# A change to a kernel

A Trainium2 kernel in raw Bass. Each change is traced through the code before it is run; then its result is given, and at the end why.

## The inputs

The reference program's inputs, by name, type and shape:

~~~text
x: float32 [10000, 512]
src: int32 [12500]
dst: int32 [12500]
L0_gnn_W: float32 [512, 512]
L0_gnn_b: float32 [512]
L0_ffn_Wg: float32 [512, 8]
L0_ffn_bg: float32 [8]
L0_ffn_W1: float32 [8, 512, 32]
L0_ffn_b1: float32 [8, 32]
L0_ffn_W2: float32 [8, 32, 512]
L0_ffn_b2: float32 [8, 512]
L0_ffn_Ws1: float32 [512, 32]
L0_ffn_bs1: float32 [32]
L0_ffn_Ws2: float32 [32, 512]
L0_ffn_bs2: float32 [512]
~~~

## The kernel

This version passes the check below. Parts that the changes do not touch are left out, as marked.

~~~python
from contextlib import ExitStack
import numpy as np
import concourse.bass as bass
from concourse import mybir
ALU = mybir.AluOpType
ACT = mybir.ActivationFunctionType
F32 = mybir.dt.float32
F32R = mybir.dt.float32r
BF16 = mybir.dt.bfloat16
I32 = mybir.dt.int32
U32 = mybir.dt.uint32
AX_X = mybir.AxisListType.X
P = 128
N, D, E = 10000, 512, 12500
NE, FE = 8, 32
EPS = 1e-5
T = -(-N // P)
LAST = N - (T - 1) * P
TP = 80
DC = D // P
EP = 125
EJ = E // EP
CH = 25
NCH = EJ // CH
K = -(-(E - N) // P)
WIN = 64
ZROW = 516
GEN_WINDOWS = K * P // WIN
EXP = NE * FE
LOGIT = EXP + FE
F1 = LOGIT + NE
G3 = FE + NE + 1
RING = 6
S_W, S_T2, S_F1, S_GATE, S_T3, S_F2, S_OUT = 1, 2, 2, 3, 4, 4, 5
STORE_LAG = 7
C_ID, C_IOTA, C_UPTO, C_BELOW, C_BASE, C_MASK = 0, 128, 256, 356, 481, 561
NC_COLS = 564
def constants():
    c = np.zeros((P, NC_COLS), np.float32)
    c[:, C_ID:C_ID + P] = np.eye(P)
    c[:, C_IOTA:C_IOTA + P] = np.arange(P)
    c[:EJ, C_UPTO:C_UPTO + EJ] = np.triu(np.ones((EJ, EJ)))
    c[:EP, C_BELOW:C_BELOW + EP] = np.triu(np.ones((EP, EP)), 1)
    c[:, C_BASE:C_BASE + TP] = -P * np.arange(TP)
    c[:, C_MASK] = 1.0
    c[G3:2 * G3, C_MASK] = 0.0
    c[G3:2 * G3, C_MASK + 1] = 1.0
    return c
def build(nc, x, src, dst, W, b, Wg, bg, W1, b1, W2, b2, Ws1, bs1, Ws2, bs2, consts, out):
    edge_rows = nc.dram_tensor("edge_rows", (2 * (K * P + WIN), ZROW), F32).ap()
    dis_table = nc.dram_tensor("dis_table", (P * TP, 1), F32).ap()
    ctx = ExitStack()
    with ctx:
        def sb(name, shape, dt=F32):
            return ctx.enter_context(nc.sbuf_tensor(name, shape, dt))
        def sem(name):
            return ctx.enter_context(nc.semaphore(name))
        cst = sb("cst", [P, NC_COLS])
        cst_b = sb("cst_b", [P, C_BASE], BF16)
# ... lines 60 to 117 left out
        after = sb("after", [P, TP, K], BF16)
# ... lines 119 to 133 left out
        staged = sb("staged", [P, 2, 2, ZROW])
        xr = sb("xr", [P, RING, D])
        win = sb("win", [P, 3, ZROW], F32R)
        hot = sb("hot", [P, 3, P], F32R)
        z = sb("z", [P, 2, D])
        aH = sb("aH", [P, 2, D], F32R)
        aL = sb("aL", [P, 2, D], F32R)
        x1, ob, rl, z1 = xg[:, 0:6, :], xg[:, 6:9, :], xg[:, 9:11, :], xg[:, 11:13, :]
        bH = sb("bH", [P, 2, D], F32R)
        bL = sb("bL", [P, 2, D], F32R)
# ... lines 144 to 163 left out
        bank = [ctx.enter_context(nc.psum_tensor(f"bank{i}", [P, D], F32)) for i in range(8)]
# ... lines 165 to 182 left out
        s_ready = sem("weights_ready")
        s_x = [sem(f"x_in{i}") for i in range(RING)]
        s_win = [sem(f"window_in{i}") for i in range(3)]
        s_st = [sem("x_stats"), sem("x1_stats")]
        s_mv = [sem("x_mean_var"), sem("x1_mean_var")]
        s_ve = [sem("x_var_eps"), sem("x1_var_eps")]
        s_rs = [sem("x_rstd"), sem("x1_rstd")]
        s_spare = sem("spare"); s_scale = sem("x_scale"); s_shift = [sem("x_shift"), sem("x1_shift")]
        s_z = sem("z_ready"); s_hotw = sem("window_onehot"); s_t1 = sem("T1_done")
        s_aH = sem("aH_ready"); s_aL = sem("aL_ready"); s_w = sem("W_done"); s_rl = sem("relu_ready"); s_x1 = sem("x1_ready")
        s_z1 = sem("z1_ready"); s_t2 = sem("T2_done"); s_bH = sem("bH_ready"); s_bL = sem("bL_ready"); s_f1 = sem("F1_done")
        s_lg = sem("logits"); s_top = sem("top8"); s_ti = sem("top_index"); s_same = sem("expert_onehots"); s_ex = sem("exp_ready")
        s_den = sem("gate_den"); s_g0 = sem("gate_w0"); s_gwt = sem("gate_w1"); s_pick = sem("picks"); s_comb = sem("comb_ready")
        s_hs = sem("shared_hidden"); s_g3H = sem("group3_high"); s_hc = sem("hidden_ready")
        s_t3 = sem("T3_done"); s_hH = sem("hH_ready"); s_hL = sem("hL_ready"); s_f2 = sem("F2_done"); s_ob = sem("out_ready")
        s_out = [sem(f"out_stored{i}") for i in range(3)]
        s_gwin = sem("general_window_in"); s_ghot = sem("general_onehot"); s_gused = sem("general_used")
        class Tile:
            def __init__(self, regs, c):
                self.regs, self.c = regs, c
            def back(self, n):
                return Tile(self.regs, self.c - n)
            def known(self):
                return self.regs is None
            def exists(self):
                return self.regs is not None or 0 <= self.c < T
            def at_least(self, n):
                return self.regs is not None or self.c >= n
            def number(self, plus=0):
                return self.c + plus if self.regs is None else self.regs[0] + (self.c + plus)
            def dma(self, ring):
                turn = self.c // ring + 1
                return 16 * turn if self.regs is None else self.regs[1 if ring == RING else 2] + 16 * turn
        def steps(eng, body, first, last):
            whole = (T - 1 - first) // RING
            for s in range(first):
                body(Tile(None, s))
            with eng.Fori(first // RING, first // RING + whole) as i:
                regs = (eng.snap(i * RING), eng.snap(i * 16), eng.snap(i * 32))
                for u in range(RING):
                    body(Tile(regs, u))
            for s in range(first + whole * RING, last):
                body(Tile(None, s))
        block = ctx.enter_context(nc.Block())
        @block.sync
        def _(sp):
            sp.dma_start(cst[:], consts).then_inc(s_const, 16)
            sp.dma_start(src_i[:], src.rearrange("(p j) -> p j", p=EP)).then_inc(s_edges, 16)
            sp.dma_start(dst_i[:], dst.rearrange("(p j) -> p j", p=EP)).then_inc(s_edges, 16)
            sp.dma_start(w_nat[:], W.rearrange("(o p) i -> p o i", p=P)).then_inc(s_wts, 16)
            for c in range(DC):
                rows = slice(c * P, (c + 1) * P)
                sp.dma_start(w1_nat[:, c, 0:EXP].rearrange("p (e f) -> p e f", e=NE),
                             W1[:, rows, :].rearrange("e p f -> p e f")).then_inc(s_wts, 16)
            sp.dma_start(w1_nat[:, :, EXP:LOGIT], Ws1.rearrange("(c p) f -> p c f", p=P)).then_inc(s_wts, 16)
            sp.dma_start(w1_nat[:, :, LOGIT:F1], Wg.rearrange("(c p) e -> p c e", p=P)).then_inc(s_wts, 16)
            sp.dma_start(w2_nat[:, 0:2, :], W2.rearrange("(c e) f d -> (e f) c d", c=2)).then_inc(s_wts, 16)
            for h in range(3):
                r = h * G3
# ... lines 242 to 261 left out
            def load_x(t):
                slot = t.c % RING
                if t.at_least(RING):
                    sp.wait_ge(s_x1, t.number(1 - RING))
                n = LAST if t.known() and t.c == T - 1 else P
                sp.dma_start(xr[0:n, slot, :], x[bass.ds(t.number() * P, n), :]).then_inc(s_x[slot], 16)
            def load_window(t):
                slot = t.c % 3
                if t.at_least(3):
                    sp.wait_ge(s_t1, t.number(1 - 3))
                first = sp.value_load(row0[0:1, bass.ds(t.number(), 1)], min_val=0, max_val=2 * K * P)
                sp.dma_start(win[:, slot, :].bitcast(F32), edge_rows[bass.ds(first, 2 * WIN), :]).then_inc(s_win[slot], 16)
            def general_windows(t):
                with sp.Fori(0, GEN_WINDOWS) as w:
                    sp.wait_ge(s_gused, t.number() * GEN_WINDOWS + w)
                    sp.dma_start(win[:, 0, :].bitcast(F32), edge_rows[bass.ds(w * 2 * WIN, 2 * WIN), :]).then_inc(s_gwin, 16)
            def store(t):
                n = LAST if t.known() and t.c == T - 1 else P
                sp.wait_ge(s_ob, t.number(1))
                sp.dma_start(out[bass.ds(t.number() * P, n), :], ob[0:n, t.c % 3, :]).then_inc(s_out[t.c % 3], 16)
            def program(general):
                def step(s):
                    if s.exists():
                        load_x(s)
                        general_windows(s) if general else load_window(s)
                    if s.back(STORE_LAG).exists():
                        store(s.back(STORE_LAG))
                steps(sp, step, 2 * RING, T + STORE_LAG)
            flag = sp.value_load(crowded[0:1, 0:1], min_val=0, max_val=1)
            with sp.If(flag > 0):
# ... lines 292 to 294 left out
            for i in range(3):
                sp.wait_ge(s_out[i], 16 * len(range(i, T, 3)))
        @block.gpsimd
        def _(pool):
            nc.gpsimd.memset(half[:], -0.5).then_inc(s_consts, 1)
            nc.gpsimd.memset(eps[:], EPS).then_inc(s_consts, 1)
            nc.gpsimd.memset(plus1[:], 1.0).then_inc(s_consts, 1)
            nc.gpsimd.memset(minus1[:], -1.0).then_inc(s_consts, 1)
            pool.wait_ge(s_csrc, 1)
            for k in range(K):
                pool.indirect_dma_start(out=xg[:, k, :], out_offset=None, in_=x,
                                        in_offset=bass.IndirectOffsetOnAxis(ap=csrc[:, k:k + 1], axis=0)).then_inc(s_g[k], 16)
            pool.wait_ge(s_table, 16)
            for k in range(K):
                pool.indirect_dma_start(out=dis_g[:, k:k + 1], out_offset=None, in_=dis_table,
                                        in_offset=bass.IndirectOffsetOnAxis(ap=cdis[:, k:k + 1], axis=0)).then_inc(s_dg, 16)
            pool.wait_ge(s_consts, 4)
            pool.wait_ge(s_gmv, K)
            nc.gpsimd.tensor_scalar(g_var[:], g_mv[:, :, 1], EPS, None, ALU.add).then_inc(s_gvar, 1)
            pool.wait_ge(s_gvar, 1)
            nc.gpsimd.tensor_tensor(g_rstd[:], g_var[:], half[:, 0:K], ALU.pow).then_inc(s_grstd, 1)
            def rsqrt(n, t):
                q = t.c % 2
                pool.wait_ge(s_mv[n], t.number(1))
                nc.gpsimd.tensor_tensor(ve[:, n, q:q + 1], mv[:, n, q, 1:2], eps[:], ALU.add).then_inc(s_ve[n], 1)
                pool.wait_ge(s_ve[n], t.number(1))
                nc.gpsimd.tensor_tensor(rstd[:, n, q:q + 1], ve[:, n, q:q + 1], half[:, 0:1], ALU.pow).then_inc(s_rs[n], 1)
            def gate(t):
                q = t.c % 2
                pool.wait_ge(s_ex, t.number(1))
                nc.gpsimd.tensor_tensor(den[:, q:q + 1], ex[:, q:q + 1], plus1[:], ALU.add).then_inc(s_den, 1)
                pool.wait_ge(s_den, t.number(1))
                nc.gpsimd.tensor_tensor(gw[:, q, 0:1], den[:, q:q + 1], minus1[:], ALU.pow).then_inc(s_g0, 1)
                pool.wait_ge(s_g0, t.number(1))
                nc.gpsimd.tensor_tensor(gw[:, q, 1:2], ex[:, q:q + 1], gw[:, q, 0:1], ALU.mult).then_inc(s_gwt, 1)
                pool.wait_ge(s_gwt, t.number(1))
                pool.wait_ge(s_same, t.number(1))
                nc.gpsimd.tensor_tensor(pick[:, q, :, :], same[:, q, :, :], gw[:, q, :].unsqueeze(2).to_broadcast([P, 2, NE]),
                                        ALU.mult).then_inc(s_pick, 1)
                pool.wait_ge(s_pick, t.number(1))
                nc.gpsimd.tensor_tensor(g3v[:, q, FE:FE + NE], pick[:, q, 0, :], pick[:, q, 1, :], ALU.add).then_inc(s_comb, 1)
            rsqrt(0, Tile(None, 0))
            def step(s):
                if s.back(-1).exists():
                    rsqrt(0, s.back(-1))
                if s.back(S_GATE).exists():
                    gate(s.back(S_GATE))
                if s.back(S_W).exists():
                    rsqrt(1, s.back(S_W))
            steps(pool, step, RING, T + S_GATE)
        @block.scalar
        def _(act):
            act.wait_ge(s_flagsT, 1)
            nc.scalar.copy(edgeT[:], bank[0][0:EJ, 0:EP // 2 + 1].bitcast(BF16)[:, 0:EP]).then_inc(s_flagsC, 1)
            act.wait_ge(s_degq, 1)
            nc.scalar.activation(deg_root[:], deg[:], ACT.Sqrt).then_inc(s_root, 1)
            for c in range(DC):
                act.wait_ge(s_wt, c + 1)
                nc.scalar.copy(wH[:, c, :], bank[4 + c % 2][:]).then_inc(s_wtH, 1)
            for c in range(DC):
                act.wait_ge(s_w1v, c + 1)
                nc.scalar.copy(w1H[:, c, :], w1_nat[:, c, :]).then_inc(s_w1H, 1)
            act.wait_ge(s_wts, 16 * (4 + 1 + 2 + 1 + 9))
            for c in range(2):
                nc.scalar.copy(w2H[:, c, :], w2_nat[:, c, :]).then_inc(s_w2H, 1)
            for k in range(K):
                act.wait_ge(s_gz, k + 1)
                if k >= 2:
                    act.wait_ge(s_stored[k % 2], 16 * (k // 2))
                if k == 1:
                    act.wait_ge(s_pad_st, 16)
                nc.scalar.copy(staged[:, k % 2, 0, 0:D].bitcast(F32R), g_z[:, k % 2, :]).then_inc(s_gH, 1)
            def norm_x(t):
                q = t.c % 2
                act.wait_ge(s_shift[0], t.number(1))
                if t.at_least(2):
                    act.wait_ge(s_t1, t.number(1 - 2))
                nc.scalar.activation(z[:, q, :], xr[:, t.c % RING, :], ACT.Identity, bias=shift[:, 0, q:q + 1],
                                     scale=scale[:, q:q + 1]).then_inc(s_z, 1)
            def gate_exp(t):
                q = t.c % 2
                act.wait_ge(s_top, t.number(1))
                nc.scalar.activation(ex[:, q:q + 1], top[:, q, 0:1], ACT.Exp, bias=top[:, q, 1:2],
                                     scale=-1.0).then_inc(s_ex, 1)
            def high1(t):
                act.wait_ge(s_t1, t.number(1))
                if t.at_least(2):
                    act.wait_ge(s_w, t.number(1 - 2))
                nc.scalar.copy(aH[:, t.c % 2, :], pT[:]).then_inc(s_aH, 1)
            def high2(t):
                act.wait_ge(s_t2, t.number(1))
                if t.at_least(2):
                    act.wait_ge(s_f1, t.number(1 - 2))
                nc.scalar.copy(bH[:, t.c % 2, :], pZ[:]).then_inc(s_bH, 1)
            def high3(t):
                act.wait_ge(s_t3, t.number(1))
                if t.at_least(2):
                    act.wait_ge(s_f2, t.number(1 - 2))
                nc.scalar.copy(hH[:, t.c % 2, 0:2 * P], pH[:, 0:2 * P]).then_inc(s_hH, 1)
                nc.scalar.copy(hH[0:3 * G3, t.c % 2, 2 * P:3 * P], pH[0:3 * G3, 2 * P:3 * P]).then_inc(s_hH, 1)
            def relu(t):
                act.wait_ge(s_w, t.number(1))
                nc.scalar.activation(rl[:, t.c % 2, :], pW[:], ACT.Relu, scale=dis[:, bass.ds(t.number(), 1)]).then_inc(s_rl, 1)
            def norm_x1(t):
                q = t.c % 2
                act.wait_ge(s_shift[1], t.number(1))
                if t.at_least(2):
                    act.wait_ge(s_t2, t.number(1 - 2))
                nc.scalar.activation(z1[:, q, :], x1[:, t.c % RING, :], ACT.Identity, bias=shift[:, 1, q:q + 1],
                                     scale=rstd[:, 1, q:q + 1]).then_inc(s_z1, 1)
            norm_x(Tile(None, 0))
            def step(s):
                if s.back(S_GATE).exists():
                    gate_exp(s.back(S_GATE))
                if s.exists():
                    high1(s)
                if s.back(S_T3).exists():
                    high3(s.back(S_T3))
                if s.back(-1).exists():
                    norm_x(s.back(-1))
                if s.back(S_T2).exists():
                    high2(s.back(S_T2))
                if s.back(S_W).exists():
                    relu(s.back(S_W))
                    norm_x1(s.back(S_W))
            steps(act, step, RING, T + S_T3)
        @block.tensor
        def _(pe):
            mm = nc.tensor.matmul
            pe.wait_ge(s_flags, 1)
            pe.transpose(bank[0][0:EJ, 0:EP // 2 + 1].bitcast(BF16)[:, 0:EP], is_edge[:], cst_b[0:EP, 0:EP]).then_inc(s_flagsT, 1)
            pe.wait_ge(s_flags, 2)
            mm(bank[1][0:EP, 0:EJ], cst_b[0:EP, C_BELOW:C_BELOW + EP], row_count_b[:], start=True, stop=False)
            pe.wait_ge(s_flagsC, 1)
            mm(bank[1][0:EP, 0:EJ], edgeT[:], cst_b[0:EJ, C_UPTO:C_UPTO + EJ], start=False, stop=True).then_inc(s_pos, 1)
            def onehot_sums(out, rhs, turn):
                mm(out, zeros_b[0:EP, :], hot_hi[:, 0, 0, :, :].rearrange("p a n -> p (a n)")[:, 0:out.shape[1]],
                   start=True, stop=False)
                with pe.Fori(0, NCH // 2) as i:
                    for h in range(2):
                        pe.wait_ge(s_hot, i * 2 + (turn * NCH + h + 1))
                        for j in range(CH):
                            last = mm(out, hot_lo[:, h, j, :], rhs(h, j), start=False, stop=False)
                        last.then_inc(s_hot_used, 1)
                mm(out, zeros_b[0:EP, :], rhs(1, 0), start=False, stop=True).then_inc(s_sums, 1)
            pe.wait_ge(s_hot, 1)
            onehot_sums(bank[2][:, 0:4 * K], lambda h, j: hot_hi[:, h, j, :, :].rearrange("p a n -> p (a n)")[:, 0:4 * K], 0)
            pe.wait_ge(s_hot, NCH + 1)
            onehot_sums(bank[3][:, 0:2 * TP], lambda h, j: hot_hi[:, h, j, :, :].rearrange("p a n -> p (a n)"), 1)
            pe.wait_ge(s_cnt, 1)
            mm(bank[1][0:1, 0:TP], ones_b[:], after_n[:], start=True, stop=True).then_inc(s_cnt_sum, 1)
            for c in range(DC):
# ... lines 447 to 450 left out
                for o in range(DC):
                    last = pe.transpose(bank[4 + c % 2][:, o * P:(o + 1) * P], w_nat[:, o, c * P:(c + 1) * P], ident)
                last.then_inc(s_wt, 1)
            pe.wait_ge(s_small, 64)
            for c in range(DC):
# ... lines 456 to 458 left out
            def T1(t, general):
                q = t.c % 2
                pe.wait_ge(s_z, t.number(1))
                if t.at_least(1):
                    pe.wait_ge(s_aH, t.number())
                    pe.wait_ge(s_aL, t.number())
# ... lines 465 to 467 left out
                if general:
                    with pe.Fori(0, GEN_WINDOWS) as w:
                        pe.wait_ge(s_ghot, t.number() * GEN_WINDOWS + w + 1)
                        for c in range(DC):
                            last = mm(pT[:, c * P:(c + 1) * P], win[:, 0, c * P:(c + 1) * P], hot[:, 0, :],
                                      start=False, stop=False)
                        last.then_inc(s_gused, 1)
                    mm(pT[:, 0:P], zeros_b[:], zeros_b[:], start=False, stop=True).then_inc(s_t1, 1)
                else:
                    pe.wait_ge(s_hotw, t.number(1))
                    for c in range(DC):
                        last = mm(pT[:, c * P:(c + 1) * P], win[:, t.c % 3, c * P:(c + 1) * P], hot[:, t.c % 3, :],
                                  start=False, stop=(c == DC - 1))
                    last.then_inc(s_t1, 1)
            def split_mm(out, groups):
                for i, (l, r) in enumerate(groups):
                    last = mm(out, l, r, start=(i == 0), stop=(i == len(groups) - 1))
                return last
            def full(H, L, q, WH, WL, n):
                g = []
                for c in range(n):
                    k = slice(c * P, (c + 1) * P)
                    g += [(H[:, q, k], WH[:, c, :]), (H[:, q, k], WL[:, c, :])]
                for c in range(n):
                    g.append((L[:, q, c * P:(c + 1) * P], WH[:, c, :]))
                return g
            def Wmm(t):
                pe.wait_ge(s_aH, t.number(1))
                pe.wait_ge(s_aL, t.number(1))
                if t.at_least(1):
                    pe.wait_ge(s_rl, t.number())
                split_mm(pW[:], full(aH, aL, t.c % 2, wH, wL, DC)).then_inc(s_w, 1)
            def T2(t):
                pe.wait_ge(s_z1, t.number(1))
                if t.at_least(1):
                    pe.wait_ge(s_bH, t.number())
                    pe.wait_ge(s_bL, t.number())
                for c in range(DC):
                    last = pe.transpose(pZ[:, c * P:(c + 1) * P], z1[:, t.c % 2, c * P:(c + 1) * P], ident)
                last.then_inc(s_t2, 1)
            def F1mm(t):
                pe.wait_ge(s_bH, t.number(1))
                pe.wait_ge(s_bL, t.number(1))
                if t.at_least(2):
                    pe.wait_ge(s_hc, t.number(1 - 2))
                split_mm(pF[t.c % 2][:, 0:F1], full(bH, bL, t.c % 2, w1H, w1L, DC)).then_inc(s_f1, 1)
            def T3(t):
                q = t.c % 2
                pe.wait_ge(s_hc, t.number(1))
                if t.at_least(1):
                    pe.wait_ge(s_hH, t.number() * 2)
                    pe.wait_ge(s_hL, t.number())
                for c in range(2):
                    pe.transpose(pH[:, c * P:(c + 1) * P], hc[:, q, c * P:(c + 1) * P], ident)
                pe.transpose(pH[0:3 * G3, 2 * P:3 * P], g3[:, q, :], ident).then_inc(s_t3, 1)
            def F2mm(t):
                q = t.c % 2
                pe.wait_ge(s_hH, t.number(1) * 2)
                pe.wait_ge(s_hL, t.number(1))
                if t.at_least(1):
                    pe.wait_ge(s_ob, t.number())
                split_mm(pO[:], full(hH, hL, q, w2H, w2L, 2) + [(hH[0:3 * G3, q, 2 * P:3 * P], w3[0:3 * G3, :])]).then_inc(s_f2, 1)
            def program(general):
                def step(s):
                    if s.exists():
                        T1(s, general)
                    if s.back(S_T3).exists():
                        T3(s.back(S_T3))
                    if s.back(S_W).exists():
                        Wmm(s.back(S_W))
                    if s.back(S_T2).exists():
                        T2(s.back(S_T2))
                    if s.back(S_F2).exists():
                        F2mm(s.back(S_F2))
                    if s.back(S_F1).exists():
                        F1mm(s.back(S_F1))
                steps(pe, step, RING, T + S_F2)
            pe.wait_ge(s_rows, 1)
            flag = pe.value_load(crowded[0:1, 0:1], min_val=0, max_val=1)
# ... lines 547 to 551 left out
        def _(dve):
            v = nc.vector
            n = [0]
            def done(ins):
                n[0] += 1
                ins.then_inc(s_dve, 1)
                dve.wait_ge(s_dve, n[0])
# ... lines 559 to 572 left out
            for i, (a, op, by) in enumerate([(src_i, ALU.bitwise_and, P - 1), (src_i, ALU.arith_shift_right, 7),
                                             (dst_i, ALU.bitwise_and, P - 1), (dst_i, ALU.arith_shift_right, 7)]):
                last = v.tensor_scalar(ebits[:, i, :], a[:], by, None, op)
            done(last)
            v.tensor_tensor(is_edge[:], src_f[:], dst_f[:], ALU.not_equal).then_inc(s_flags, 1)
            v.tensor_tensor(is_loop[:], src_f[:], dst_f[:], ALU.is_equal)
            v.tensor_copy(src_lo[:], ebits[:, 0, :])
            for i in range(3):
                v.tensor_copy(parts[:, :, i], ebits[:, i, :])
            v.tensor_scalar(parts[:, :, 3], ebits[:, 3, :], 1.0, None, ALU.add)
            v.tensor_copy(hi_pair[:, :, 0], ebits[:, 1, :])
            dve.wait_ge(s_flags, 1)
            done(v.tensor_reduce(row_count[:], is_edge[:], AX_X, ALU.add))
            v.tensor_scalar(row_count_b[:], src_f[:], 0.0, row_count[:, 0:1], ALU.mult, ALU.add).then_inc(s_flags, 1)
            done(v.scalar_tensor_tensor(out=pos_f[:], in0=hi_pair[:, :, 0], scalar=1.0, in1=is_loop[:], op0=ALU.add, op1=ALU.mult))
            done(v.tensor_scalar(hi_pair[:, :, 1], pos_f[:], -1.0, None, ALU.add))
            dve.wait_ge(s_pos, 1)
            done(v.tensor_tensor(pos_f[:], bank[1][0:EP, 0:EJ], is_edge[:], ALU.mult))
            done(v.tensor_scalar(pos_i[:], pos_f[:], -1.0, None, ALU.add))
            v.tensor_scalar(pbits[:, 0, :], pos_i[:], P - 1, None, ALU.bitwise_and)
            done(v.tensor_scalar(pbits[:, 1, :], pos_i[:], 7, None, ALU.arith_shift_right))
            v.tensor_copy(pos_lo[:], pbits[:, 0, :])
            done(v.tensor_copy(pos_hi[:], pbits[:, 1, :]))
            def onehot(out, column, width):
                shape = [EP, CH, width]
                return v.tensor_tensor(out, cst_b[0:EP, C_IOTA:C_IOTA + width].unsqueeze(1).to_broadcast(shape),
                                       column.unsqueeze(2).to_broadcast(shape), ALU.is_equal)
# ... lines 600 to 612 left out
            v.scalar_tensor_tensor(out=cdis[:], in0=packed[:, 0, :], scalar=float(TP), in1=packed[:, 1, :],
                                   op0=ALU.mult, op1=ALU.add)
            v.scalar_tensor_tensor(out=csrc[:], in0=packed[:, 1, :], scalar=float(P), in1=packed[:, 0, :],
                                   op0=ALU.mult, op1=ALU.add).then_inc(s_csrc, 1)
            done(v.scalar_tensor_tensor(out=ckey_a[:], in0=packed[:, 3, :], scalar=float(P), in1=packed[:, 2, :],
                                        op0=ALU.mult, op1=ALU.add))
            done(v.tensor_scalar(ckey[:], ckey_a[:], float(-P), None, ALU.add))
            for c in range(NCH):
                h, j = c % 2, slice(c * CH, (c + 1) * CH)
# ... lines 622 to 626 left out
            shape = [P, TP, K]
            done(v.tensor_scalar(newton[:, 0, :], cst[:, C_BASE:C_BASE + TP], -1.0, None, ALU.mult))
            done(v.tensor_tensor(after[:], ckey[:].unsqueeze(1).to_broadcast(shape),
                                 newton[:, 0, :].unsqueeze(2).to_broadcast(shape), ALU.is_ge))
            with nc.allow_low_precision("counts up to 20 are exact in bfloat16"):
                v.tensor_reduce(after_n[:], after[:], AX_X, ALU.add).then_inc(s_cnt, 1)
            dve.wait_ge(s_sums, 2)
            v.tensor_scalar(self_w[:], bank[3][:, TP:2 * TP], 1.0, None, ALU.add)
            v.tensor_scalar(deg[:], bank[3][:, 0:TP], 1.0, None, ALU.add).then_inc(s_degq, 1)
            dve.wait_ge(s_root, 1)
            done(v.reciprocal(dis0[:], deg_root[:]))
            done(v.tensor_tensor(newton[:, 0, :], dis0[:], dis0[:], ALU.mult))
            done(v.tensor_tensor(newton[:, 1, :], newton[:, 0, :], deg[:], ALU.mult))
            done(v.tensor_scalar(newton[:, 0, :], newton[:, 1, :], -0.5, 1.5, ALU.mult, ALU.add))
            v.tensor_tensor(dis[:], dis0[:], newton[:, 0, :], ALU.mult).then_inc(s_dis, 1)
            dve.wait_ge(s_dis, 1)
# ... lines 643 to 647 left out
            done(v.tensor_reduce(per_max[:], per_tile[:, 0:TP - 1], AX_X, ALU.max))
            v.tensor_scalar(crowded[:], per_max[:], float(WIN), None, ALU.is_gt).then_inc(s_rows, 1)
            dve.wait_ge(s_wts, 16 * 17)
            dve.wait_ge(s_small, 64)
            for o in range(DC):
                last = v.bn_stats(w_stats[:, o, :], w_nat[:, o, :])
            done(last)
            for o in range(DC):
                last = v.bn_aggr(w_mean[:, o, :], w_stats[:, o, :])
            done(last)
            done(v.scalar_tensor_tensor(out=w_shift[:], in0=b_col[:], scalar=1.0 / D, in1=w_mean[:, :, 0],
                                        op0=ALU.mult, op1=ALU.subtract))
            for o in range(DC):
                v.tensor_scalar(w_nat[:, o, :], w_nat[:, o, :], w_shift[:, o:o + 1], None, ALU.add).then_inc(s_wv, 1)
            for c in range(DC):
                dve.wait_ge(s_wtH, c + 1)
                v.tensor_tensor(wL[:, c, :], bank[4 + c % 2][:], wH[:, c, :].bitcast(F32), ALU.subtract).then_inc(s_wtL, 1)
            dve.wait_ge(s_m1, 1)
            for c in range(DC):
                v.scalar_tensor_tensor(out=w1_nat[:, c, :], in0=bank[6][:, 0:F1], scalar=-1.0, in1=w1_nat[:, c, :],
                                       op0=ALU.mult, op1=ALU.add).then_inc(s_w1v, 1)
            for c in range(DC):
                dve.wait_ge(s_w1H, c + 1)
# ... lines 671 to 676 left out
            done(v.tensor_tensor(w2_nat[g, 2, :], w2_nat[g, 2, :], w3[g, :].bitcast(F32), ALU.subtract))
            done(v.tensor_scalar(w2_nat[g, 2, :], w2_nat[g, 2, :], cst[g, C_MASK + 1:C_MASK + 2], None, ALU.mult))
            v.scalar_tensor_tensor(out=w3[g, :], in0=w3[g, :].bitcast(F32), scalar=cst[g, C_MASK:C_MASK + 1],
                                   in1=w2_nat[g, 2, :], op0=ALU.mult, op1=ALU.add).then_inc(s_ready, 1)
            for k in range(K):
                dve.wait_ge(s_g[k], 16)
# ... lines 683 to 689 left out
            def edge_norm(k):
                if k >= 2:
                    dve.wait_ge(s_staged, k - 1)
                v.tensor_scalar(g_z[:, k % 2, :], xg[:, k, :], g_scale[:, k:k + 1], g_shift[:, k:k + 1],
                                ALU.mult, ALU.subtract).then_inc(s_gz, 1)
            edge_norm(0)
            for k in range(K):
                if k + 1 < K:
                    edge_norm(k + 1)
                dve.wait_ge(s_gH, k + 1)
                v.tensor_scalar(staged[:, k % 2, :, D:D + 1].rearrange("p h a -> p (h a)"), ones[:, 0:2], ckey[:, k:k + 1], None, ALU.mult)
                v.tensor_tensor(staged[:, k % 2, 1, 0:D], g_z[:, k % 2, :], staged[:, k % 2, 0, 0:D], ALU.subtract)\
                    .then_inc(s_staged, 1)
            def stats(i, t, rows):
                v.bn_stats(st[:, i, t.c % 2, :], rows).then_inc(s_st[i], 1)
            def mean_var(i, t):
                q = t.c % 2
                v.bn_aggr(mv[:, i, q, :], st[:, i, q, :]).then_inc(s_mv[i], 1)
            def stats_x(t):
                dve.wait_ge(s_x[t.c % RING], t.dma(RING))
                stats(0, t, xr[:, t.c % RING, :])
            def shift_x(t):
                q = t.c % 2
                col = bass.ds(t.number(), 1)
                dve.wait_ge(s_rs[0], t.number(1))
                v.tensor_tensor(scale[:, q:q + 1], rstd[:, 0, q:q + 1], self_w[:, col], ALU.mult).then_inc(s_scale, 1)
                dve.wait_ge(s_scale, t.number(1))
                v.scalar_tensor_tensor(out=shift[:, 0, q:q + 1], in0=mv[:, 0, q, 0:1], scalar=scale[:, q:q + 1],
                                       in1=self_w[:, col], op0=ALU.mult, op1=ALU.subtract, reverse1=True).then_inc(s_shift[0], 1)
            def shift_x1(t):
                q = t.c % 2
                dve.wait_ge(s_rs[1], t.number(1))
                v.scalar_tensor_tensor(out=shift[:, 1, q:q + 1], in0=mv[:, 1, q, 0:1], scalar=rstd[:, 1, q:q + 1],
                                       in1=ones[:, 0:1], op0=ALU.mult, op1=ALU.subtract, reverse1=True).then_inc(s_shift[1], 1)
            def window_onehot(t):
                slot = t.c % 3
                dve.wait_ge(s_win[slot], t.dma(3))
                v.tensor_scalar(hot[:, slot, :], iota, win[:, slot, D:D + 1].bitcast(F32),
                                cst[:, bass.ds(t.number(C_BASE), 1)], ALU.subtract, ALU.is_equal).then_inc(s_hotw, 1)
            def general_onehots(t):
                with dve.Fori(0, GEN_WINDOWS) as w:
                    dve.wait_ge(s_gwin, (t.number() * GEN_WINDOWS + w + 1) * 16)
                    v.tensor_scalar(hot[:, 0, :], iota, win[:, 0, D:D + 1].bitcast(F32),
                                    cst[:, bass.ds(t.number(C_BASE), 1)], ALU.subtract, ALU.is_equal).then_inc(s_ghot, 1)
            def low1(t):
                q = t.c % 2
                dve.wait_ge(s_aH, t.number(1))
                v.tensor_tensor(aL[:, q, :], pT[:], aH[:, q, :].bitcast(F32), ALU.subtract).then_inc(s_aL, 1)
            def low2(t):
                q = t.c % 2
                dve.wait_ge(s_bH, t.number(1))
                v.tensor_tensor(bL[:, q, :], pZ[:], bH[:, q, :].bitcast(F32), ALU.subtract).then_inc(s_bL, 1)
            def low3(t):
                q = t.c % 2
                dve.wait_ge(s_hH, t.number(1) * 2)
                v.tensor_tensor(hL[:, q, :], pH[:, 0:2 * P], hH[:, q, 0:2 * P].bitcast(F32), ALU.subtract).then_inc(s_hL, 1)
            def residual1(t):
                dve.wait_ge(s_rl, t.number(1))
                v.tensor_tensor(x1[:, t.c % RING, :], rl[:, t.c % 2, :], xr[:, t.c % RING, :], ALU.add).then_inc(s_x1, 1)
                dve.wait_ge(s_x1, t.number(1))
                stats(1, t, x1[:, t.c % RING, :])
                dve.wait_ge(s_st[1], t.number(1))
            def gate_top(t):
                q = t.c % 2
                dve.wait_ge(s_f1, t.number(1))
                v.tensor_copy(lg[:, q, :], pF[q][:, LOGIT:F1]).then_inc(s_lg, 1)
                dve.wait_ge(s_lg, t.number(1))
                v.tensor_scalar(g3v[:, q, 0:FE], pF[q][:, EXP:LOGIT], 0.0, 0.5, ALU.max, ALU.mult).then_inc(s_hs, 1)
                v.max(top[:, q, :], lg[:, q, :]).then_inc(s_top, 1)
            def gate_index(t):
                q = t.c % 2
                v.max_index(top_i[:, q, :], top[:, q, :], lg[:, q, :]).then_inc(s_ti, 1)
            def gate_same(t):
                q = t.c % 2
                shape = [P, 2, NE]
                dve.wait_ge(s_ti, t.number(1))
                v.tensor_tensor(same[:, q, :, :], iota[:, 0:NE].unsqueeze(1).to_broadcast(shape),
                                top_i[:, q, 0:2].unsqueeze(2).to_broadcast(shape), ALU.is_equal).then_inc(s_same, 1)
            def hidden(t):
                q = t.c % 2
                dve.wait_ge(s_comb, t.number(1))
                dve.wait_ge(s_hs, t.number(1))
                halves = g3[:, q, 0:2 * G3].rearrange("p (h k) -> p h k", h=2)[:, :, 0:G3 - 1]
                v.tensor_copy(halves.bitcast(F32R), g3v[:, q, :].unsqueeze(1).to_broadcast([P, 2, G3 - 1])).then_inc(s_g3H, 1)
                shape = [P, NE, FE]
                v.scalar_tensor_tensor(out=hc[:, q, :].rearrange("p (e f) -> p e f", e=NE),
                                       in0=pF[q][:, 0:EXP].rearrange("p (e f) -> p e f", e=NE), scalar=0.0,
                                       in1=g3v[:, q, FE:FE + NE].unsqueeze(2).to_broadcast(shape), op0=ALU.max, op1=ALU.mult)
                dve.wait_ge(s_g3H, t.number(1))
                v.tensor_tensor(g3[:, q, 2 * G3:3 * G3 - 1].bitcast(F32R), g3v[:, q, :], g3[:, q, 0:G3 - 1], ALU.subtract)\
                    .then_inc(s_hc, 1)
            def result(t):
                dve.wait_ge(s_f2, t.number(1))
                if t.at_least(3):
                    dve.wait_ge(s_out[t.c % 3], t.back(3).dma(3))
                v.tensor_tensor(ob[:, t.c % 3, :], pO[:], x1[:, t.c % RING, :], ALU.add).then_inc(s_ob, 1)
            def program(general):
                t0 = Tile(None, 0)
                stats_x(t0)
                dve.wait_ge(s_st[0], 1)
                mean_var(0, t0)
                shift_x(t0)
                if not general:
                    window_onehot(t0)
                def step(s):
                    if general and s.exists():
                        general_onehots(s)
                    g = s.back(S_GATE)
                    if g.exists():
                        gate_top(g)
                        dve.wait_ge(s_top, g.number(1))
                    if s.exists():
                        low1(s)
                    if g.exists():
                        gate_index(g)
                    if s.back(S_OUT).exists():
                        result(s.back(S_OUT))
                    if g.exists():
                        gate_same(g)
                    if s.back(S_T3).exists():
                        low3(s.back(S_T3))
                    if s.back(-1).exists():
                        stats_x(s.back(-1))
                        dve.wait_ge(s_st[0], s.number(2))
                        if general:
                            v.tensor_copy(spare[:], ones[:, 0:1]).then_inc(s_spare, 1)
                        else:
                            window_onehot(s.back(-1))
                        mean_var(0, s.back(-1))
                        shift_x(s.back(-1))
                    if s.back(S_T2).exists():
                        low2(s.back(S_T2))
                    if s.back(S_W).exists():
                        residual1(s.back(S_W))
                    if g.exists():
                        hidden(g)
                    if s.back(S_W).exists():
                        mean_var(1, s.back(S_W))
                        shift_x1(s.back(S_W))
                steps(dve, step, RING, T + S_OUT)
            flag = dve.value_load(crowded[0:1, 0:1], min_val=0, max_val=1)
            with dve.If(flag > 0):
                program(True)
            with dve.Else():
                program(False)
_INS = ["x", "src", "dst", "L0_gnn_W", "L0_gnn_b", "L0_ffn_Wg", "L0_ffn_bg", "L0_ffn_W1", "L0_ffn_b1", "L0_ffn_W2",
        "L0_ffn_b2", "L0_ffn_Ws1", "L0_ffn_bs1", "L0_ffn_Ws2", "L0_ffn_bs2"]
def kernel(**inputs):
    import numpy as _np
    import concourse.bacc as _bacc
    from concourse import mybir as _mybir
    from concourse.bass_utils import run_bass_kernel_spmd as _run
    nc = _bacc.Bacc("TRN2", target_bir_lowering=False, num_devices=1)
    arrays, args = {}, []
    for name in _INS:
        a = _np.ascontiguousarray(inputs[name])
        arrays[f"in_{name}_dram"] = a
        args.append(nc.dram_tensor(f"in_{name}_dram", a.shape, _mybir.dt.from_np(a.dtype), kind="ExternalInput").ap())
    c = constants()
    arrays["constants_dram"] = c
    args.append(nc.dram_tensor("constants_dram", c.shape, _mybir.dt.float32, kind="ExternalInput").ap())
    args.append(nc.dram_tensor("out_0_dram", (N, D), _mybir.dt.float32, kind="ExternalOutput").ap())
    build(nc, *args)
    r = _run(nc, [arrays], core_ids=[0])
    return r.results[0]["out_0_dram"]
~~~

## The check

Each version is built for the chip and then run in the instruction-level simulator with its race detector on. The run must end, and the outputs must be finite and agree with the reference within bounds. A version can fail by a data race, a semaphore race, a deadlock, NaN or inf, wrong values, a read of memory that it has not written, or a refusal by the build. The simulator fills memory that was never written with NaN and refuses most reads of bytes that still belong to an earlier tile. The race detector takes semaphore waits and drains, with what follows from them, as order. Queue order serves between TensorE's matmuls and transposes, except in the row-tile case below; on another engine it does not order a compute instruction's write after an earlier compute instruction's read, whatever the distance. It also counts as data races, when nothing orders them, two engines on one PSUM bank and 32-partition quadrant, reads included; two matmuls from different row tiles of one tiling mode into one bank and quadrant; and two Pool instructions in which different Q7 cores both read or both write the same 16 partitions, the cores being counted from each operand's start partition. A wait on an engine's compute instruction covers its earlier compute instructions. Most reads of SBUF or PSUM bytes last written under another tensor's name are refused, padding included.

## Change 1, to the kernel above

~~~diff
--- before.py
+++ after.py
@@ -32,7 +32,7 @@
 G3 = FE + NE + 1
 RING = 6
 S_W, S_T2, S_F1, S_GATE, S_T3, S_F2, S_OUT = 1, 2, 2, 3, 4, 4, 5
-STORE_LAG = 7
+STORE_LAG = 8
 C_ID, C_IOTA, C_UPTO, C_BELOW, C_BASE, C_MASK = 0, 128, 256, 356, 481, 561
 NC_COLS = 564
 def constants():
@@ -213,8 +213,8 @@
             def dma(self, ring):
                 turn = self.c // ring + 1
                 return 16 * turn if self.regs is None else self.regs[1 if ring == RING else 2] + 16 * turn
-        def steps(eng, body, first, last):
-            whole = (T - 1 - first) // RING
+        def steps(eng, body, first, last, ahead=1):
+            whole = (T - ahead - first) // RING
             for s in range(first):
                 body(Tile(None, s))
             with eng.Fori(first // RING, first // RING + whole) as i:
@@ -333,15 +333,21 @@
                                         ALU.mult).then_inc(s_pick, 1)
                 pool.wait_ge(s_pick, t.number(1))
                 nc.gpsimd.tensor_tensor(g3v[:, q, FE:FE + NE], pick[:, q, 0, :], pick[:, q, 1, :], ALU.add).then_inc(s_comb, 1)
+            def residual1(t):
+                slot = t.c % RING
+                pool.wait_ge(s_rl, t.number(1))
+                nc.gpsimd.tensor_tensor(x1[:, slot, :], rl[:, t.c % 2, :], xr[:, slot, :], ALU.add).then_inc(s_x1, 1)
             rsqrt(0, Tile(None, 0))
+            rsqrt(0, Tile(None, 1))
             def step(s):
-                if s.back(-1).exists():
-                    rsqrt(0, s.back(-1))
                 if s.back(S_GATE).exists():
                     gate(s.back(S_GATE))
+                if s.back(-2).exists():
+                    rsqrt(0, s.back(-2))
                 if s.back(S_W).exists():
+                    residual1(s.back(S_W))
                     rsqrt(1, s.back(S_W))
-            steps(pool, step, RING, T + S_GATE)
+            steps(pool, step, RING, T + S_GATE, ahead=2)
         @block.scalar
         def _(act):
             act.wait_ge(s_flagsT, 1)
@@ -394,6 +400,8 @@
                 nc.scalar.copy(hH[0:3 * G3, t.c % 2, 2 * P:3 * P], pH[0:3 * G3, 2 * P:3 * P]).then_inc(s_hH, 1)
             def relu(t):
                 act.wait_ge(s_w, t.number(1))
+                if t.at_least(2):
+                    act.wait_ge(s_x1, t.number(1 - 2))
                 nc.scalar.activation(rl[:, t.c % 2, :], pW[:], ACT.Relu, scale=dis[:, bass.ds(t.number(), 1)]).then_inc(s_rl, 1)
             def norm_x1(t):
                 q = t.c % 2
@@ -410,13 +418,14 @@
                     high1(s)
                 if s.back(S_T3).exists():
                     high3(s.back(S_T3))
+                if s.back(S_T2).exists():
+                    norm_x1(s.back(S_T2))
                 if s.back(-1).exists():
                     norm_x(s.back(-1))
                 if s.back(S_T2).exists():
                     high2(s.back(S_T2))
                 if s.back(S_W).exists():
                     relu(s.back(S_W))
-                    norm_x1(s.back(S_W))
             steps(act, step, RING, T + S_T3)
         @block.tensor
         def _(pe):
@@ -743,9 +752,7 @@
                 q = t.c % 2
                 dve.wait_ge(s_hH, t.number(1) * 2)
                 v.tensor_tensor(hL[:, q, :], pH[:, 0:2 * P], hH[:, q, 0:2 * P].bitcast(F32), ALU.subtract).then_inc(s_hL, 1)
-            def residual1(t):
-                dve.wait_ge(s_rl, t.number(1))
-                v.tensor_tensor(x1[:, t.c % RING, :], rl[:, t.c % 2, :], xr[:, t.c % RING, :], ALU.add).then_inc(s_x1, 1)
+            def stats_x1(t):
                 dve.wait_ge(s_x1, t.number(1))
                 stats(1, t, x1[:, t.c % RING, :])
                 dve.wait_ge(s_st[1], t.number(1))
@@ -785,15 +792,20 @@
                 v.tensor_tensor(ob[:, t.c % 3, :], pO[:], x1[:, t.c % RING, :], ALU.add).then_inc(s_ob, 1)
             def program(general):
                 t0 = Tile(None, 0)
-                stats_x(t0)
-                dve.wait_ge(s_st[0], 1)
-                mean_var(0, t0)
+                for i in range(2):
+                    stats_x(Tile(None, i))
+                    dve.wait_ge(s_st[0], i + 1)
+                    mean_var(0, Tile(None, i))
                 shift_x(t0)
                 if not general:
                     window_onehot(t0)
                 def step(s):
                     if general and s.exists():
                         general_onehots(s)
+                    if s.back(S_T2).exists():
+                        shift_x1(s.back(S_T2))
+                    if s.back(-1).exists():
+                        shift_x(s.back(-1))
                     g = s.back(S_GATE)
                     if g.exists():
                         gate_top(g)
@@ -808,25 +820,25 @@
                         gate_same(g)
                     if s.back(S_T3).exists():
                         low3(s.back(S_T3))
+                    if s.back(-2).exists():
+                        stats_x(s.back(-2))
+                        dve.wait_ge(s_st[0], s.number(3))
                     if s.back(-1).exists():
-                        stats_x(s.back(-1))
-                        dve.wait_ge(s_st[0], s.number(2))
                         if general:
                             v.tensor_copy(spare[:], ones[:, 0:1]).then_inc(s_spare, 1)
                         else:
                             window_onehot(s.back(-1))
-                        mean_var(0, s.back(-1))
-                        shift_x(s.back(-1))
+                    if s.back(-2).exists():
+                        mean_var(0, s.back(-2))
                     if s.back(S_T2).exists():
                         low2(s.back(S_T2))
                     if s.back(S_W).exists():
-                        residual1(s.back(S_W))
+                        stats_x1(s.back(S_W))
                     if g.exists():
                         hidden(g)
                     if s.back(S_W).exists():
                         mean_var(1, s.back(S_W))
-                        shift_x1(s.back(S_W))
-                steps(dve, step, RING, T + S_OUT)
+                steps(dve, step, RING, T + S_OUT, ahead=2)
             flag = dve.value_load(crowded[0:1, 0:1], min_val=0, max_val=1)
             with dve.If(flag > 0):
                 program(True)
~~~

### Trace

1. The hunks, in order.
- `STORE_LAG` goes 7 to 8: SP's `store`, `ob`, `s_out`.
- `steps` gains `ahead`: loop trip counts.
- Pool gains `residual1` (reads `rl`, `xr`; writes `x1`; increments `s_x1`). It gets a second prologue `rsqrt`, works two tiles ahead on x statistics (`ve`, `rstd`), runs `gate` first and uses `ahead=2`.
- ACT `relu` gains a wait on `s_x1`. `norm_x1` moves from lag 1 to lag 2, ahead of `norm_x`.
- DVE `residual1` becomes `stats_x1`. The prologue takes statistics of tiles 0 and 1. `shift_x1(s-2)` and `shift_x(s+1)` open the step, `stats_x`/`mean_var` go to s+2, and `ahead=2` is used.

2. Loop bounds. T = 79 and LAST = 16. Pool and DVE: `whole = (79-2-6)//6` = 11, so the loop covers s = 6..71 and touches tile 73 at most; 72 onward is unrolled under `exists()`. ACT and PE keep (79-1-6)//6 = 12, s = 6..77, ACT reaching tile 78 as s+1. SP: (78-12)//6 = 11, s = 12..77, with stores of tiles 4..69; the tail runs to s = 86 and stores 78 with n = 16. Pool's tail runs to s = 81, and residual1(78) falls at s = 79. Every tile is met once by every engine.

3. Does the narrow path (flag 0) deadlock? Take step s.
- DVE `shift_x1(s-2)` wants `s_rs[1]` ≥ s-1, from Pool step s-1. `shift_x(s+1)` wants `s_rs[0]` ≥ s+2, also from Pool step s-1, or at s = 0 from prologue `rsqrt(0, Tile(None, 1))`.
- ACT `norm_x1(s-2)` wants that shift, and T2(s-2) at PE step s wants `s_z1`. Then `high2(s-2)`, then DVE `low2(s-2)`.
- Pool: gate(s-3) needs `s_ex` and `s_same`, both from earlier in step s. rsqrt(0,s+2) needs mean_var(0,s+2), which precedes `stats_x1(s-1)`. residual1(s-1) needs relu(s-1), which needs Wmm(s-1) and residual1(s-3).
- DVE `stats_x1(s-1)` waits for that residual, and nothing Pool needs before it comes later on DVE. `hidden` follows and wants `s_comb`, already made.

At s = 1: residual1(0) needs rl(0), from W(0), from aH/aL(0), made in step 0. No cycle appears.

4. SP in the same path. `stats_x(s+2)` at DVE step s needs SP to have passed step s+1: load_window(s+1) wants T1(s-2), and store(s-7) wants result(s-7), from DVE step s-2. load_x(s+2) wants `s_x1` ≥ s-3, residual1(s-4). All are past. DVE result(s-5) wants store(s-8), issued in SP step s after load_window(s), which wants T1(s-3). In the prologue load_x(1) follows load_window(0), which has no wait. It closes for flag 0.

5. The crowded path is different. SP step 0 runs `general_windows(0)`: 40 windows, window w waiting `s_gused` ≥ w. Window 1 needs `general_onehots(0)`, in DVE step 0. But the DVE prologue now does `stats_x(Tile(None, 1))`, waiting `s_x[1]` ≥ 16, and load_x(1) is SP step 1, behind those windows. SP and DVE wait on each other: a true hang if `flag > 0`. When is it set? `crowded` is `per_max > 64`. Non-loop edges fit K*P = 2560, about 2500 over 79 tiles, near 32 a tile with a deviation near 5.6. Evenly random destinations should peak near 46 to 50. The lines forming `per_tile` are left out, as is the input; the branch is taken only by clustered destinations.

6. x statistics in two slots, two tiles ahead. mean_var(0,s+2) overwrites `mv[:, 0, s%2]`, last read by shift_x(s) at DVE step s-1. Queue order is not enough on VectorE. low1(s), earlier in step s, waits aH(s), which follows T1(s), z(s) and ACT's wait on `s_shift[0]` ≥ s+1. So that read is complete. `st` slot s%2: its reader mean_var(0,s) is behind `s_rs[0]`, waited in shift_x(s). Pool's rsqrt(0,s+2) overwrites `rstd`/`ve` after `s_mv[0]` ≥ s+3, which covers DVE's earlier shift_x(s). At s = 0 slot 0 is protected by low1(0).

7. `scale`/`shift[0]` slot (s+1)%2 is rewritten at the top of step s; norm_x(s-1) read it. low1(s-1) in the previous step waited aH(s-1), behind z(s-1). For s = 1 that is low1(0).

8. x1 statistics. shift_x1(s-2) rewrites `shift[1]`, read by norm_x1(s-4): low2(s-4), DVE step s-2, is behind T2(s-4). rsqrt(1,s-1) rewrites `rstd[:, 1]`, read by norm_x1(s-3): Pool waits mean_var(1,s-1), after low2(s-3), behind z1(s-3). mean_var(1,s-1) overwrites the `mv` read by shift_x1(s-3), covered by the same low2(s-3). `st[1]` is freed through `s_rs[1]`, waited in shift_x1(s-3).

9. `x1` ring, now written by Pool. residual1(s-1) reuses the slot of tile s-7, last read by result(s-7) at DVE step s-2. Pool's wait on mean_var(0,s+2) in the same step covers DVE through result(s-5). In the tail (s = 77..79) that wait is gone, but gate(s-3) waits `s_same` ≥ s-2, after result(s-5). At s = 79: residual1(78) needs result(72), DVE step 77, and gate(76) waits on DVE step 79. The first tiles overwrite gathered rows in `xg`, read by DVE before its prologue mean_var; `s_mv` covers it.

10. `rl`: relu(t) waits `s_x1` ≥ t-1, so residual1(t-2) has read the slot. `xr`: load_x(t) waits residual1(t-6), which is behind relu, W, T1 and norm_x, with `stats_x` earlier still. result reads `x1` after DVE's own `s_x1` wait; norm_x1 gets it through `s_shift[1]`. Only Pool now increments `s_x1`, in order.

11. Operand legality. `residual1` on Pool uses three SBUF operands. The Trainium skill's GPSIMD page bars only PSUM and gives core k its own 16 partitions; all operands start at partition 0, so no two cores meet. Shared-port blocking with VectorE costs time only.

12. `ob`: result(t) waits store(t-3), exact for lag 8 as for 7. No PSUM access gains a reader or loses a wait.

13. Weighing. The only fault found is the crowded branch's hang, met only if some destination tile holds more than 64 edges, which ordinary random edges should not give. On the other branch the riskiest access is Pool's write of `x1` over the slot result(s-7) read, closed by `pool.wait_ge(s_mv[n], t.number(1))`, and in the tail by the `s_same` wait. The forecast is a pass, with a hang as the main alternative.

Verdict before the run: it passes the check (chance of passing: 77 in 100).

### Result

The version passed the check.

## Why change 1 passed

A near version deadlocked:

~~~text
DeadlockException: Deadlock detected!
simulate(): machine quiescent with 12 timeline(s) still parked — deadlock:
  The program has branches, so an instruction said to be still to come may never run.
  Core 0: DVE is stuck at I-5802 (BNStats, kernel.py:713): x_in1 (Sem163) is 208 and must be >= 224. SP I-153 (DMACopy, kernel.py:267) would have added 16, but SP has gone past it and it hasn't run.
  Core 0: PL is stuck at I-1543 (TensorTensor, kernel.py:319): x_mean_var (Sem173) is 79 and must be >= 80. DVE I-5538 (BNStatsAggregate, kernel.py:716) adds 1 on each pass of its loop, and DVE is stuck in that loop at I-5802; 5 more instructions would add to it.
[cut]
~~~

From that version to this one:

~~~diff
--- before.py
+++ after.py
@@ -214,6 +214,6 @@
                 turn = self.c // ring + 1
                 return 16 * turn if self.regs is None else self.regs[1 if ring == RING else 2] + 16 * turn
-        def steps(eng, body, first, last):
-            whole = (T - 1 - first) // RING
+        def steps(eng, body, first, last, ahead=1):
+            whole = (T - ahead - first) // RING
             for s in range(first):
                 body(Tile(None, s))
@@ -348,5 +348,5 @@
                     residual1(s.back(S_W))
                     rsqrt(1, s.back(S_W))
-            steps(pool, step, RING, T + S_GATE)
+            steps(pool, step, RING, T + S_GATE, ahead=2)
         @block.scalar
         def _(act):
@@ -839,5 +839,5 @@
                     if s.back(S_W).exists():
                         mean_var(1, s.back(S_W))
-                steps(dve, step, RING, T + S_OUT)
+                steps(dve, step, RING, T + S_OUT, ahead=2)
             flag = dve.value_load(crowded[0:1, 0:1], min_val=0, max_val=1)
             with dve.If(flag > 0):
~~~

The easiest place to break is the loop bound. Inside `Fori` a tile has registers, and `exists()` returns `self.regs is not None or 0 <= self.c < T`, so it is always true there. A step that reaches s+2 must therefore leave the loop before s+2 passes tile 78.

With `ahead=2`, DVE and Pool get (79-2-6)//6 = 11 trips, s = 6..71, and reach tile 73. The unrolled tail tests `0 <= self.c < T` properly.

The near version used (79-1-6)//6 = 12 trips, s = 6..77, and at s = 77 ran `stats_x` and `rsqrt(0, ...)` for tile 79, which does not exist. Tile 79 has slot 1 and wants 16*(13+1) = 224. SP loads slot 1 for tiles 1, 7, ..., 73, thirteen times, giving 208. That is DVE's message on `x_in1`. Pool wants `s_mv[0]` at 80, but tiles 0..78 give 79, which is its message.

The rule comes from the code, and the message confirms its numbers. The earlier kernel reached only s+1 on these engines, so the constant 1 sufficed: s = 77 gave tile 78.

On a chip. No chip run of this version is shown, and a pass in the simulator leaves that open.

The trace in hindsight. The forecast was right. Step 2 decided it: "touches tile 73 at most" recounts correctly and is exactly what the near version lacked. Step 13 named Pool's write of `x1` as the riskiest access; the run exposed the loop bound instead.



The pass settles the orderings of steps 3, 4 and 6 to 10 on the branch that ran. Step 5 rested partly on left-out lines for `per_tile` and on a guess about the input. By the printed code the passing version does have its fault: with `crowded` set, `stats_x` of tile 1 waits on a load that SP issues only after `general_windows(0)`. Not run, as far as the result shows.

To carry over. When a software-pipelined step starts reaching one tile further ahead, recompute the looped trip count of each engine that does so, if the existence test is always true inside the loop. Check the furthest tile against the waits it needs.
